# A change to a kernel

A Trainium2 kernel in raw Bass. Each change is traced through the code before it is run; then its result is given, and at the end why.

## The inputs

From the reference program:

~~~python
kernel_name = 'mk_adaln_d1_jaxref_r4_26d60f'
~~~

The reference program's inputs, by name, type and shape:

~~~text
L0_attn_X: float32 [2, 1024, 512]
L0_attn_W_in: float32 [512, 1536]
L0_attn_b_in: float32 [1536]
L0_attn_W_out: float32 [512, 512]
L0_attn_b_out: float32 [512]
L0_attn_gamma: float32 [512]
L0_attn_beta: float32 [512]
L0_ffn_gate_w: float32 [512, 8]
L0_ffn_w_gate: float32 [8, 512, 352]
L0_ffn_w_up: float32 [8, 512, 352]
L0_ffn_w_down: float32 [8, 352, 512]
L0_ffn_sw_gate: float32 [512, 704]
L0_ffn_sw_up: float32 [512, 704]
L0_ffn_sw_down: float32 [704, 512]
L0_c: float32 [2, 512]
L0_wmod: float32 [512, 3072]
~~~

## The kernel

This version passes the check below. Parts that the changes do not touch are left out, as marked.

~~~python
import numpy as np
import concourse.bass as bass
from concourse import mybir
from contextlib import ExitStack
F32, F32R, I32 = mybir.dt.float32, mybir.dt.float32r, mybir.dt.int32
ALU, ACT, AX = mybir.AluOpType, mybir.ActivationFunctionType, mybir.AxisListType
P = 128
B, S, D = 2, 1024, 512
T = B * S
NT = T // P
GT = 4
GN = GT * P
NG = T // GN
DC = D // P
ROT = D // 2
EPS = 1e-5
E, H, HS = 8, 352, 704
SM = [min(P, HS - P * m) for m in range(-(-HS // P))]
RM = [min(P, H - P * m) for m in range(-(-H // P))]
NS, NR = len(SM), len(RM)
CT = 5
CAP = CT * P
# ... lines 23 to 28 stand in the diff
WEIGHTS = ["sa", "ca", "K", "V", "ga", "sb", "cb", "gb", "Q", "O"]
PIECES = [(w, h) for w in WEIGHTS for h in range(2)]
PIECES += [(w, k) for k in range(DC) for w in ("sgate", "sup")]
PIECES += [("sdown", k) for k in range(NS // 2)]
MODS = [w for w in WEIGHTS if w in MOD]
EARLY = 8
SPLITS = [p for p in PIECES if p[0] not in MOD]
def build(nc, X, W_in, b_in, W_out, b_out, gamma, beta, gate_w, w_gate, w_up, w_down,
          sw_gate, sw_up, sw_down, c, wmod, cos_t, sin_t, out):
    def dram(name, shape, dt=F32):
        return nc.dram_tensor(name, shape, dt, kind="Internal").ap()
    mod_d = dram("mod_d", [B, 6 * D])
# ... lines 41 to 47 stand in the diff
        def sem(name):
            return ctx.enter_context(nc.semaphore(name))
        def region(stack):
            return lambda name, shape, dt=F32: stack.enter_context(nc.sbuf_tensor(name, shape, dt))
        sb = region(ctx)
        with ExitStack() as r_phase:
            al = region(r_phase)
            ew0 = al("ew0", [P, 2, EW], F32R)
            ht0 = al("ht0", [P, 2, DC, CAP], F32R)
            picked = al("picked", [P, CT, D])
        with ExitStack() as start:
            al = region(start)
            al("xt_head", [P, NG // 2, 2 * DC * GN])
            early = al("early", [P, EARLY, 2 * D])
        xt = sb("xt", [P, NG, 2, DC, GN], F32R)
        with ExitStack() as a1_phase:
            al = region(a1_phase)
            wkv = al("wkv", [P, 2, 2, DC, D], F32R)
            cos = al("cos", [P, S])
            sin = al("sin", [P, S])
            sq = al("sq", [P, 2, GN])
        with ExitStack() as r_phase:
            ew1 = region(r_phase)("ew1", [P, 2, EW], F32R)
        sgu = sb("sgu", [P, 2, DC, 2 * HS], F32R)
        UP_LAST, UP_COL = HS, HS + SM[-1]
        bc_s = sb("bc_s", [P, B, D])
        bc_c = sb("bc_c", [P, B, D])
        bc_ga = sb("bc_ga", [P, B, D])
        bc_gb = sb("bc_gb", [P, B, D])
        bout, mabs = bc_gb[:, 0, :], bc_gb[0:B, 1, :]
        ident = sb("ident", [P, P])
        ones = sb("ones", [P, P])
        upper = sb("upper", [P, P])
        nhalf = sb("nhalf", [P, 2 * GT])
        cT = sb("cT", [P, DC, B])
        scT = sb("scT", [P, DC, B])
        gb_col = sb("gb_col", [P, 2, DC])
        b_col = sb("b_col", [P, 3, DC])
        a_part = sb("a_part", [P, NG, DC])
        a_col = sb("a_col", [P, B, 2, DC])
        st6 = sb("st6", [P, GT, 6])
        mv = sb("mv", [P, GT, 2])
        ve = sb("ve", [P, GT])
        rs = sb("rs", [P, GT])
        nrm = sb("nrm", [P, GT, 2])
        rnm = sb("rnm", [P, GT, 2])
        wtok = sb("wtok", [P, GT])
        gw = sb("gw", [P, DC, E])
        lg = sb("lg", [P, NT, E])
        cntf = sb("cntf", [P, 2])
        loops = sb("loops", [P, 1], I32)
        gi = sb("gi", [P, 2, CT], I32)
# ... lines 100 to 105 stand in the diff
                al1 = region(a1_phase)
                rows1 = al1("rows1", [P, GT, D])
                rk = al1("rk", [P, 2, GN])
                rv = al1("rv", [P, 2, GN])
            wq = al("wq", [P, 2, DC, D], F32R)
            with ExitStack() as a1_phase:
                al1 = region(a1_phase)
# ... lines 113 to 115 left out
            wo = al("wo", [P, 2, DC, D], F32R)
            with ExitStack() as a1_phase:
                al1 = region(a1_phase)
                atmp = al1("atmp", [P, 2, GN])
                kt = al1("kt", [P, 2, DC, GN])
                v03 = al1("v03", [P, GN])
                mrow = al1("mrow", [B, D])
            qa = al("qa", [P, 2, DC, GN], F32R)
# ... lines 124 to 129 stand in the diff
            with ExitStack() as r_phase:
                al2 = region(r_phase)
                gtR = al2("gtR", [P, 2, NR, CAP], F32R)
                y = al2("y", [P, CT, D])
                gsel = al2("gsel", [P, CT, D])
                ht1 = al2("ht1", [P, 2, DC, CAP], F32R)
            sd = al("sd", [P, 2, NS, D], F32R)
            gtS = al("gtS", [P, 2, NS, GN], F32R)
            xrow = al("xrow", [P, 2, D])
            srow = al("srow", [P, 2, D])
            with ExitStack() as routing:
                al2 = region(routing)
                iota8 = al2("iota8", [P, NT, E])
                sc = al2("sc", [P, NT, E])
                eq = al2("eq", [P, NT, E])
                oh = al2("oh", [P, 2, NT, E])
                both = al2("both", [P, NT, E])
# ... lines 147 to 162 stand in the diff
        a1_rows = (rows, rows1)
        ygate = bc_gb
        bank = [ctx.enter_context(nc.psum_tensor(f"bank{i}", [P, GN], F32)) for i in range(8)]
        T_BANKS, KV_BANKS, NORM_BANK, W_BANK = (0, 1), (2, 3, 4, 5), 6, 7
        GATE_BANKS, UP_BANKS, DOWN_BANKS, RT_BANKS = (2, 4), (3, 5), (6, 7), (0, 1)
        Q_BANKS, Y_BANKS, LG_BANK, FIRST_BANKS = (2, 3, 4), (6, 7, 0, 5), 1, (2, 3, 4, 5)
        def t2_bank(g, k):
            if g == NG - 1:
                return bank[Y_BANKS[k]]
            return bank[Q_BANKS[(DC * (g + 2) + 1 + k) % 3] if k < 2 else Y_BANKS[k]]
        def s_down_bank(t):
            return bank[(6, 7, 0)[t % 3] if t < NT - GT else (6, 7)[t % 2]]
# ... lines 175 to 193 left out
        w_mm, a_done, a_ready = sem("w_mm"), sem("a_done"), sem("a_ready")
        q_mm, qa_hi, qa_lo, y_mm = sem("q_mm"), sem("qa_hi"), sem("qa_lo"), sem("y_mm")
        base_in = [sem(f"base_in{j}") for j in range(GT)]
        x2_ready, h2_half, h2_ready = sem("x2_ready"), sem("h2_half"), sem("h2_ready")
# ... lines 198 to 204 stand in the diff
        slots_ready, loops_ready, cols_ready = sem("slots_ready"), sem("loops_ready"), sem("cols_ready")
        s_gu_mm, s_silu, s_mul, s_hi, s_lo = sem("s_gu_mm"), sem("s_silu"), sem("s_mul"), sem("s_hi"), sem("s_lo")
        s_down_mm, s_row = sem("s_down_mm"), sem("s_row")
        x2_in = [sem(f"x2_in{i}") for i in range(2)]
# ... lines 209 to 211 left out
        gi_ready, si_ready, picked_in = sem("gi_ready"), sem("si_ready"), sem("picked_in")
# ... lines 213 to 235 left out
        def split_views(n, part):
            w, h = PIECES[n]
            src = piece_slot(n)
            if w in ("sgate", "sup"):
                if w == "sgate":
                    return [(sgu[:, part, h, 0:HS], src[:, 0:HS])]
                full = HS - SM[-1]
                return [(sgu[:, part, h, UP_LAST:UP_COL], src[:, full:HS]), (sgu[:, part, h, UP_COL:], src[:, 0:full])]
            if w == "sdown":
                return [(sd[0:SM[m], part, m, :], src[0:SM[m], (m % 2) * D:(m % 2 + 1) * D]) for m in (2 * h, 2 * h + 1)]
            ks = slice(2 * h, 2 * h + 2)
            src = src.rearrange("p (k n) -> p k n", k=2)
            if w == "O":
                return [(wo[:, part, ks, :], src)]
            dst = wq[:, part, ks, :] if w == "Q" else wkv[:, part, w == "V", ks, :]
            return [(dst[:, :, 0:ROT].rearrange("p k (two f) -> p k two f", two=2),
                     src[:, :, 0:ROT].rearrange("p k (f two) -> p k two f", two=2)),
# ... lines 253 to 255 left out
        def _(sp):
            def load_piece(n):
# ... lines 258 to 271 left out
                if w == "sdown":
                    at = 2 * h * P
# ... lines 274 to 277 left out
                    else:
                        sp.dma_start(dst[:, 0, :], sw_down[at:at + P, :]).then_inc(piece_in[n % 2], 16)
                        sp.dma_start(dst[0:SM[-1], 1, :], sw_down[at + P:HS, :]).then_inc(piece_in[n % 2], 16)
# ... lines 281 to 286 left out
                else:
                    col = D * ("Q", "K", "V").index(w) if w in "QKV" else D * MOD.index(w)
# ... lines 289 to 299 left out
            def store_mod(i):
                col = D * MOD.index(MODS[i])
                sp.wait_ge(mod_row, i - 1)
                sp.dma_start(mod_d[:, col:col + D], mrow[:, :]).then_inc(mod_out, 16)
            def spread_mod(i):
                w = MODS[i]
                col = D * MOD.index(w)
# ... lines 307 to 313 left out
                sp.dma_start(dst[:, :, :], mod_d[:, col:col + D].partition_broadcast(P)).then_inc(bc_in[i], 16)
# ... lines 315 to 373 left out
            for g in range(NG):
# ... lines 375 to 380 left out
                for j in range(GT):
# ... lines 382 to 384 left out
                    sp.wait_ge(h2_ready, t + 1)
                    sp.dma_start(tile_rows(h2_d, t), hx[:, j, :]).then_inc(h2_out[j], 16)
                if g == 0:
# ... lines 388 to 395 stand in the diff
                sp.wait_ge(x2_out[t % GT], 16 * (t // GT + 1))
                sp.dma_start(xrow[:, t % 2, :], tile_rows(x2_d, t)).then_inc(x2_in[t % 2], 16)
            def store_s(t):
# ... lines 399 to 402 left out
            def load_expert(w, par, pieces=range(3)):
                e = w % E if isinstance(w, int) else sp.snap(w % E)
                before = None if isinstance(w, int) else [sp.snap(3 * w + q - 1) for q in range(3)]
                for q in pieces:
# ... lines 407 to 411 left out
                    if q < 2:
                        src = (w_gate, w_up)[q][bass.ds(e, 1), :, :].rearrange("e (k p) n -> p (e k) n", p=P)
                        dst = ewst[:, slot, 0:DC * H].rearrange("p (k n) -> p k n", k=DC)
                        sp.dma_start(dst, src).then_inc(ew_in[q], 16)
                    else:
                        full = H // P
                        dst = ewst[:, slot, 0:full * D].rearrange("p (k n) -> p k n", k=full)
                        src = w_down[bass.ds(e, 1), 0:full * P, :].rearrange("e (k p) n -> p (e k) n", p=P)
                        sp.dma_start(dst, src).then_inc(ew_in[q], 16)
                        sp.dma_start(ewst[0:RM[-1], slot, full * D:NR * D],
                                     w_down[bass.ds(e, 1), full * P:H, :].rearrange("e p n -> p (e n)"))\
                            .then_inc(ew_in[q], 16)
            sp.wait_ge(t2_lo, NT)
            sp.wait_ge(lg_mm, NG)
            load_x2(0)
# ... lines 427 to 434 stand in the diff
                    load_expert(0, 0, (2,))
                store_s(t)
            sp.wait_ge(loops_ready, 1)
# ... lines 438 to 442 left out
        def _(pool):
            steps = [0]
            def link(ins):
                steps[0] += 1
                ins.then_inc(pool_step, 1)
                pool.wait_ge(pool_step, steps[0])
            for i, begun in enumerate((added, y_ready, down_mm, r_lo, r_mul)):
# ... lines 450 to 453 left out
            pool.affine_select(out=ident[:, :], in_=ident[:, :], compare_op=ALU.not_equal, fill=1.0,
                               base=0, pattern=[[-1, P]], channel_multiplier=1).then_inc(consts, 1)
            pool.wait_ge(consts, 3)
            pool.affine_select(out=upper[:, :], in_=ones[:, :], compare_op=ALU.is_gt, fill=0.0,
                               base=0, pattern=[[1, P]], channel_multiplier=-1).then_inc(consts, 1)
# ... lines 459 to 463 left out
            def add_bias(g, j):
# ... lines 465 to 467 left out
                pool.tensor_tensor(hb_slot(g, j), hx[:, j, :], bout, ALU.add).then_inc(h_read, 1)
            def finish_base(g, j):
                row = a1_rows[g % 2][:, j, :]
                pool.wait_ge(h_read, GT * g + j + 1)
                link(pool.tensor_tensor(hb_slot(g, j), hb_slot(g, j), bc_ga[:, g // (NG // B), :], ALU.mult))
                pool.tensor_tensor(row, row, hb_slot(g, j), ALU.add).then_inc(base_ready, 1)
# ... lines 474 to 486 left out
            def turn_v(g):
                at = slice((g * GN) % S, (g * GN) % S + GN)
# ... lines 489 to 492 left out
                pool.tensor_tensor(rv[:, 0, :], even, cos[:, at], ALU.mult)
                link(pool.tensor_tensor(rv[:, 1, :], odd, sin[:, at], ALU.mult))
                pool.tensor_tensor(even, even, sin[:, at], ALU.mult)
                link(pool.tensor_tensor(odd, odd, cos[:, at], ALU.mult))
                link(pool.tensor_tensor(odd, even, odd, ALU.add))
                pool.tensor_tensor(even, rv[:, 0, :], rv[:, 1, :], ALU.subtract).then_inc(v_turned, 1)
            def token_weights(g):
# ... lines 500 to 503 left out
                pool.tensor_tensor(wtok[:, :], rnm[:, :, 0], rnm[:, :, 1], ALU.mult).then_inc(w_ready, 1)
            def split_kv_lo(n):
                arrived(pool, n)
                pool.wait_ge(hi_done, SPLITS.index(PIECES[n]) + 1)
                for (dst, src), (hi, _) in zip(split_views(n, 1), split_views(n, 0)):
                    last = pool.tensor_tensor(dst, src, hi.bitcast(F32), ALU.subtract)
# ... lines 510 to 532 left out
            for g in range(NG):
                norm_power(2 * NG + g)
                for j in range(GT):
                    pool.wait_ge(h2_half, GT * g + j + 1)
# ... lines 537 to 554 stand in the diff
                if not isinstance(w, int) or w:
                    pool.wait_ge(rt_mm, CT * w)
                pool.nop(nofuse=True)
                for j in range(CT):
                    pool.indirect_dma_start(out=picked[:, j, :], out_offset=None, in_=h2_d,
# ... lines 560 to 566 stand in the diff
                    pool.nop(nofuse=True)
                    pool.indirect_dma_start(out=out, out_offset=bass.IndirectOffsetOnAxis(ap=si[:, par, j:j + 1], axis=0),
                                            in_=y[:, j, :], in_offset=None, compute_op=ALU.add).then_inc(y_out, 16)
                pool.wait_ge(y_out, 16 * CT * (u + 1))
                pool.nop(nofuse=True).then_inc(added, 1)
            pool.wait_ge(cols_ready, 1)
            pool.wait_ge(s_gu_mm, NS * NG)
            for j in range(GT):
                pool.wait_ge(h2_out[j], 16 * NG)
# ... lines 576 to 587 left out
        def _(act):
# ... lines 589 to 594 left out
            def transposed(g):
                for k in range(DC):
# ... lines 597 to 600 left out
                    src = bank[T_BANKS[k % 2]][:, :]
                    nc.scalar.activation(atmp[:, k % 2, :], src, ACT.Identity,
                                         bias=gb_col[:, 1, k:k + 1], scale=gb_col[:, 0, k:k + 1])
                    nc.scalar.activation(xt[:, g, 0, k, :], src, ACT.Identity, bias=gb_col[:, 1, k:k + 1],
                                         scale=gb_col[:, 0, k:k + 1]).then_inc(t_hi, 1)
            def copy_kv(g, n):
# ... lines 607 to 614 left out
                src = bank[KV_BANKS[n % 4]][:, :]
# ... lines 616 to 640 left out
            def scaled_q(g):
                b = g // 2
                act.wait_ge(a_ready, b + 1)
                for m in range(DC):
# ... lines 645 to 654 left out
                    col = dict(bias=a_col[:, b, 1, m:m + 1], scale=a_col[:, b, 0, m:m + 1])
                    nc.scalar.activation(tmp[:, m, :], src, ACT.Identity, **col)
                    nc.scalar.activation(qa[:, 0, m, :], src, ACT.Identity, **col).then_inc(qa_hi, 1)
            def transposed2(g):
                for k in range(DC):
                    n = DC * g + k
                    act.wait_ge(t2_mm, n + 1)
# ... lines 662 to 665 left out
                    nc.scalar.activation(xt[:, g, 0, k, :], src, ACT.Copy).then_inc(t2_hi, 1)
            def s_silu_of(g, m):
                n = NS * g + m
                r = SM[m]
                act.wait_ge(s_gu_mm, n + 1)
                if n >= 3:
                    act.wait_ge(s_lo, n - 2)
                nc.scalar.activation(gbuf[n % 3][0:r, :], bank[GATE_BANKS[m % 2]][0:r, :], ACT.Silu).then_inc(s_silu, 1)
# ... lines 674 to 692 left out
            def expert_hi(w, par, q):
# ... lines 694 to 696 left out
                if not isinstance(w, int):
                    act.wait_ge(down_mm, CT * (w - 1) + 1)
# ... lines 699 to 705 left out
            def picked_hi(w, par, steps):
                for s in steps:
                    act.wait_ge(rt_mm, CT * w + s + 1)
# ... lines 709 to 714 left out
            def select_gb(u, par, j):
                if j == 0:
                    act.wait_ge(wc_ready, u + 1)
                    act.wait_ge(y_ready, CT * u + 1)
# ... lines 719 to 727 left out
            def r_hi_of(u, par, c):
# ... lines 729 to 731 left out
                if c == 0:
                    act.wait_ge(down_mm, CT * u + 1)
# ... lines 734 to 779 left out
        def _(dve):
            steps = [0]
            def link(ins):
                steps[0] += 1
                ins.then_inc(dve_step, 1)
                dve.wait_ge(dve_step, steps[0])
            def split_lo(n):
# ... lines 787 to 790 left out
                for (dst, src), (hi, _) in zip(split_views(n, 1), his):
                    last = dve.tensor_tensor(dst, src, hi.bitcast(F32), ALU.subtract)
# ... lines 793 to 826 left out
            def first_norm(g):
# ... lines 828 to 838 left out
                for j in range(GT):
                    last = dve.tensor_tensor(hx[:, j, :], hx[:, j, :], bc_c[:, b, :], ALU.mult)
                link(last)
                for j in range(GT):
                    dve.tensor_tensor(hx[:, j, :], hx[:, j, :], bc_s[:, b, :], ALU.add).then_inc(h_ready, 1)
# ... lines 844 to 851 left out
            def transposed_lo(g):
                for k in range(DC):
                    dve.wait_ge(t_hi, DC * g + k + 1)
                    dve.tensor_tensor(xt[:, g, 1, k, :], atmp[:, k % 2, :], xt[:, g, 0, k, :].bitcast(F32),
                                      ALU.subtract).then_inc(t_lo, 1)
            def turn_k(g):
                at = slice((g * GN) % S, (g * GN) % S + GN)
# ... lines 859 to 866 left out
            def product(g, m):
# ... lines 868 to 872 left out
                dve.tensor_tensor(k, k, kv_slot(g, 1, m), ALU.mult).then_inc(prod, 1)
            def sum_products(g):
                dve.wait_ge(w_mm, g + 1)
                dve.wait_ge(prod, DC * (g + 1))
                for m in range(DC):
                    weighted = kv_slot(g, 0, m)
                    dve.tensor_tensor_reduce(out=weighted, in0=weighted,
                                             in1=bank[W_BANK][:, :], scale=1.0, scalar=0.0, op0=ALU.mult,
                                             op1=ALU.add, accum_out=a_part[:, g, m:m + 1]).then_inc(a_done, 1)
            def finish_a(b):
# ... lines 883 to 886 left out
                dve.tensor_tensor(a_col[:, b, 1, :], a_col[:, b, 0, :], b_col[:, 2, :], ALU.mult).then_inc(a_ready, 1)
            def first_vectors(b):
                dve.wait_ge(first_mm, 2 * b + 1)
                dve.tensor_copy(bc_s[:, b, :], bank[FIRST_BANKS[2 * b]][:, :]).then_inc(first_read, 1)
                dve.wait_ge(first_mm, 2 * b + 2)
                dve.tensor_scalar_add(bc_c[:, b, :], bank[FIRST_BANKS[2 * b + 1]][:, :], 1.0).then_inc(first_read, 1)
# ... lines 893 to 902 left out
            for g in range(NG):
# ... lines 904 to 926 left out
                dve.tensor_copy(nrm[:, :, :], bank[NORM_BANK][:, 0:2 * GT].rearrange("p (t k) -> p t k", k=2))\
# ... lines 928 to 934 left out
            def qa_lo_parts(g):
                for m in range(DC):
                    dve.wait_ge(qa_hi, DC * g + m + 1)
                    dve.tensor_tensor(qa[:, 1, m, :], tmp[:, m, :], qa[:, 0, m, :].bitcast(F32), ALU.subtract)\
                        .then_inc(qa_lo, 1)
            def residual(g):
                for j in range(GT):
                    t = GT * g + j
                    dve.wait_ge(y_mm, t + 1)
                    link(dve.tensor_tensor(ygate[:, j % 2, :], bank[Y_BANKS[t % GT]][:, :], bc_ga[:, g // (NG // B), :],
                                           ALU.mult))
                    dve.wait_ge(base_in[j], 16 * (g + 1))
                    dve.tensor_tensor(rows[:, j, :], rows[:, j, :], ygate[:, j % 2, :], ALU.add).then_inc(x2_ready, 1)
                dve.wait_ge(x2_ready, GT * (g + 1))
                statistics(rows)
            def ffn_norm(g):
                dve.wait_ge(rs_ready, 2 * NG + g + 1)
                if g:
                    dve.wait_ge(t2_mm, DC * g)
                    for j in range(GT):
                        dve.wait_ge(h2_out[j], 16 * g)
# ... lines 956 to 958 left out
                for j in range(GT):
                    dve.tensor_tensor(hx[:, j, :], hx[:, j, :], bc_c[:, g // (NG // B), :], ALU.mult)\
                        .then_inc(h2_half, 1)
            def transposed2_lo(g):
                for k in range(DC):
# ... lines 964 to 969 stand in the diff
                dve.wait_ge(s_silu, n + 1)
                up = bank[GATE_BANKS[m % 2]][r:P, :] if r == P // 2 else bank[UP_BANKS[m % 2]][0:r, :]
                dve.tensor_tensor(gbuf[n % 3][0:r, :], gbuf[n % 3][0:r, :], up, ALU.mult)\
                    .then_inc(s_mul, 1)
            def s_lo_of(g, m):
# ... lines 975 to 977 left out
                dve.tensor_tensor(gtS[0:r, 1, m, :], gbuf[n % 3][0:r, :], gtS[0:r, 0, m, :].bitcast(F32), ALU.subtract)\
                    .then_inc(s_lo, 1)
            def shared(g):
                for m in range(NS):
                    if g == 0 and m == 4:
                        transposed2_lo(NG - 1)
                    s_mul_of(g, m)
                    if m:
# ... lines 986 to 991 stand in the diff
                for j in tiles:
                    t = GT * g + j
                    dve.wait_ge(s_down_mm, t + 1)
                    link(dve.tensor_tensor(srow[:, t % 2, :], s_down_bank(t)[:, :], bc_gb[:, b, :], ALU.mult))
                    dve.wait_ge(x2_in[t % 2], 16 * (t // 2 + 1))
                    dve.tensor_tensor(xrow[:, t % 2, :], xrow[:, t % 2, :], srow[:, t % 2, :], ALU.add).then_inc(s_row, 1)
            full_e = [P, NT, E]
            def gate_scores():
                dve.wait_ge(lg_mm, NG)
                link(dve.tensor_copy(lg[:, :, :], bank[LG_BANK][:, 0:NT * E].rearrange("p (t e) -> p t e", e=E)))
                link(dve.tensor_reduce(mx[:, 0, :, 0], lg[:, :, :], AX.X, ALU.max))
                dve.tensor_tensor(sc[:, :, :], lg[:, :, :], mx[:, 0, :, :].to_broadcast(full_e), ALU.subtract)\
                    .then_inc(lg_ready, 1)
            def highest_score():
                dve.wait_ge(exp_ready, 1)
                dve.wait_ge(tab_ready, 1)
                link(dve.tensor_reduce(mx[:, 0, :, 0], sc[:, :, :], AX.X, ALU.add))
                link(dve.reciprocal(mx[:, 1, :, 0], mx[:, 0, :, 0]))
                link(dve.tensor_tensor(sc[:, :, :], sc[:, :, :], mx[:, 1, :, :].to_broadcast(full_e), ALU.mult))
                top(0)
                link(dve.scalar_tensor_tensor(sc[:, :, :], oh[:, 0, :, :], -2.0, sc[:, :, :], ALU.mult, ALU.add))
            def second_score():
                top(1)
                dve.tensor_tensor(both[:, :, :], oh[:, 0, :, :], oh[:, 1, :, :], ALU.add).then_inc(both_ready, 1)
            def top(k):
                link(dve.tensor_reduce(wt[:, k, :, 0], sc[:, :, :], AX.X, ALU.max))
                link(dve.tensor_tensor(eq[:, :, :], sc[:, :, :], wt[:, k, :, :].to_broadcast(full_e), ALU.is_equal))
                link(dve.tensor_tensor(eq[:, :, :], eq[:, :, :], iota8[:, :, :], ALU.mult))
                link(dve.tensor_reduce(ix[:, k, :, 0], eq[:, :, :], AX.X, ALU.min))
                link(dve.tensor_tensor(oh[:, k, :, :], iota8[:, :, :], ix[:, k, :, :].to_broadcast(full_e), ALU.is_equal))
            def slots():
                dve.wait_ge(rank_mm, 1)
                src = bank[LG_BANK][:, NT * E:3 * NT * E].rearrange("p (i t e) -> p i t e", i=2, e=E)
                dve.tensor_copy(within[:, :, :], src[:, 0, :, :])
                link(dve.tensor_copy(upto[:, 0, :, :], src[:, 1, :, :]))
                dve.tensor_copy(upto[:, 1, :, :], upto[:, 0, :, :]).then_inc(rank_read, 1)
                dve.wait_ge(rank_read, 1)
                at, step = 1, 1
                while step < NT:
                    dve.tensor_copy(upto[:, 3 - at, 0:step, :], upto[:, at, 0:step, :])
                    link(dve.tensor_tensor(upto[:, 3 - at, step:NT, :], upto[:, at, step:NT, :],
                                           upto[:, at, 0:NT - step, :], ALU.add))
                    at, step = 3 - at, 2 * step
                link(dve.tensor_reduce(cntf[:, 0:1], upto[:, at, NT - 1, :], AX.X, ALU.max))
                link(dve.tensor_single_scalar(cntf[:, 1:2], cntf[:, 0:1], float(CAP), ALU.is_gt))
                for r in range(2, ROUNDS):
                    link(dve.scalar_tensor_tensor(cntf[:, 1:2], cntf[:, 0:1], float(CAP * r), cntf[:, 1:2], ALU.is_gt, ALU.add))
                link(dve.tensor_scalar(cntf[:, 1:2], cntf[:, 1:2], E / 2, E / 2, ALU.mult, ALU.add))
                dve.tensor_copy(loops[:, :], cntf[:, 1:2]).then_inc(loops_ready, 1)
                link(dve.tensor_tensor(upto[:, 0, :, :], upto[:, at, :, :], upto[:, 0, :, :], ALU.subtract))
                link(dve.tensor_tensor(within[:, :, :], within[:, :, :], upto[:, 0, :, :], ALU.add))
                for k in range(2):
                    link(dve.tensor_tensor(upto[:, 1 + k, :, :], oh[:, k, :, :], within[:, :, :], ALU.mult))
                    link(dve.tensor_reduce(rr[:, k, :, 0], upto[:, 1 + k, :, :], AX.X, ALU.add))
                def flat(a):
                    return a[:, :, :, :].rearrange("p k t o -> p (k t o)")
                link(dve.tensor_single_scalar(flat(rd), flat(rr), float(CAP), ALU.is_ge))
                for r in range(2, ROUNDS):
                    link(dve.scalar_tensor_tensor(flat(rd), flat(rr), float(CAP * r), flat(rd), ALU.is_ge, ALU.add))
                link(dve.scalar_tensor_tensor(flat(rr), flat(rd), -float(CAP), flat(rr), ALU.mult, ALU.add))
                link(dve.tensor_single_scalar(flat(qq), flat(rr), float(P), ALU.is_ge))
                for r in range(2, CT):
                    link(dve.scalar_tensor_tensor(flat(qq), flat(rr), float(P * r), flat(qq), ALU.is_ge, ALU.add))
                link(dve.scalar_tensor_tensor(flat(rr), flat(qq), -float(P), flat(rr), ALU.mult, ALU.add))
# ... lines 1056 to 1070 stand in the diff
                slot = (par + q) % 2
                dve.wait_ge(ew_hi, 3 * w + q + 1)
                parts = [(P, lo, hi, 0)]
                if q == 2:
                    full = H // P * D
                    parts = [(P, lo, lo + full, 0), (RM[-1], lo + full, hi, full)]
                for r, a, z, at in parts:
                    last = dve.tensor_tensor(ew[par][0:r, 1, a:z], ewst[0:r, slot, at:at + z - a],
                                             ew[par][0:r, 0, a:z].bitcast(F32), ALU.subtract)
                last.then_inc(ew_lo, 1)
            def picked_lo(w, par, steps):
                for s in steps:
                    dve.wait_ge(rt_hi, CT * w + s + 1)
                    src = bank[RT_BANKS[(par + s) % 2]][:, :]
                    at = (slice(s, s + 1), slice(0, GN)) if s < DC else (slice(0, DC), slice(GN, CAP))
                    src = src.rearrange("p (k t) -> p k t", k=1 if s < DC else DC)
                    dve.tensor_tensor(ht[par][:, 1, at[0], at[1]], src, ht[par][:, 0, at[0], at[1]].bitcast(F32),
                                      ALU.subtract).then_inc(rt_lo, 1)
            def turn_columns(w, par):
                dve.tensor_copy(wc[:, par, :, :], w01[:, :, bass.ds(w * CT, CT)]).then_inc(wc_ready, 1)
            def select_gb(u, par, j):
                dve.wait_ge(gs_ready, CT * u + j + 1)
                dve.scalar_tensor_tensor(gsel[:, j, :], bc_gb[:, 0, :], wc[:, par, 0, j:j + 1], gsel[:, j, :],
                                         ALU.mult, ALU.add).then_inc(gsel_ready, 1)
            def r_mul_of(u, c):
# ... lines 1096 to 1098 left out
                dve.tensor_tensor(gbuf[c % 3][0:r, 0:HALF], gbuf[c % 3][0:r, 0:HALF], bank[UP_BANKS[c % 2]][0:r, 0:HALF], ALU.mult)\
                    .then_inc(r_mul, 1)
            def r_lo_of(u, c):
                half, m = divmod(c, NR)
                r, at = RM[m], slice(half * HALF, (half + 1) * HALF)
                dve.wait_ge(r_hi, 2 * NR * u + c + 1)
                dve.tensor_tensor(gtR[0:r, 1, m, at], gbuf[c % 3][0:r, 0:HALF], gtR[0:r, 0, m, at].bitcast(F32), ALU.subtract)\
                    .then_inc(r_lo, 1)
            def expert_rows(u, j, par):
                dve.wait_ge(down_mm, CT * u + j + 1 + 1)
                dve.wait_ge(gsel_ready, CT * u + j + 1)
                if j == 0:
                    dve.wait_ge(added, u + 1)
                dve.tensor_tensor(y[:, j, :], bank[DOWN_BANKS[(par + j) % 2]][:, :], gsel[:, j, :], ALU.mult)\
# ... lines 1113 to 1127 left out
            dve.wait_ge(bc_in[5], 16)
            highest_score()
            shared_rows(0)
            second_score()
# ... lines 1132 to 1140 stand in the diff
            expert_lo(0, 0, 2)
            shared_rows(3, (0, 1))
            picked_lo(0, 0, range(CT))
            shared_rows(3, (2, 3))
# ... lines 1145 to 1149 left out
            with dve.Fori(0, n) as i:
                for par in range(2):
# ... lines 1152 to 1167 left out
                    for j in range(CT):
                        expert_rows(u, j, par)
        @block.tensor
        def _(pe):
            def product3(dst, a, b, first, last):
                nc.tensor.matmul(dst, a[0], b[0], start=first, stop=False)
                nc.tensor.matmul(dst, a[0], b[1], start=False, stop=False)
                return nc.tensor.matmul(dst, a[1], b[0], start=False, stop=last)
            def spread_matmul(b, i):
                for h in range(2):
                    n = PIECES.index((MODS[i], h))
                    arrived(pe, n)
                    for k in range(2):
                        last = nc.tensor.matmul(bank[FIRST_BANKS[2 * b + i]][:, :],
# ... lines 1182 to 1239 left out
            def q_matmul(g, chunks=range(DC)):
                for m in chunks:
# ... lines 1242 to 1244 left out
                    for k in range(DC):
                        last = product3(bank[Q_BANKS[n % 3]][:, :], [wq[:, s, k, m * P:(m + 1) * P] for s in range(2)],
                                        [xt[:, g, s, k, :] for s in range(2)], k == 0, k == DC - 1)
# ... lines 1248 to 1278 left out
            def shared_gate_up(g, chunks=range(NS)):
                for m in chunks:
                    n, r = NS * g + m, SM[m]
                    if g == 0:
                        pe.wait_ge(t2_hi, (DC * (NG - 1) - 2 if m == 0 else DC * (NG - 1)) if m < NS - 1 else DC * NG)
                    if n >= 2:
                        pe.wait_ge(s_mul, n - 1)
                    if r == P // 2:
                        for k in range(DC):
                            last = product3(bank[GATE_BANKS[m % 2]][:, :], [sgu[:, s, k, m * P:UP_COL] for s in range(2)],
                                            [xt[:, g, s, k, :] for s in range(2)], k == 0, k == DC - 1)
                        last.then_inc(s_gu_mm, 1)
                        continue
                    for i, to in enumerate((GATE_BANKS, UP_BANKS)):
                        for k in range(DC):
                            last = product3(bank[to[m % 2]][0:r, :], [sgu[:, s, k, i * UP_COL + m * P:i * UP_COL + m * P + r]
# ... lines 1295 to 1300 stand in the diff
                        for j in (2 * pair, 2 * pair + 1):
                            t = GT * g + j
                            if chunks[0] == 0 and t >= 3:
                                pe.wait_ge(s_row, t - 2 if t < NT - GT else t - 1)
                            for m in chunks:
                                if j == 0 or m == NS - 1:
                                    pe.wait_ge(s_lo, NS * g + m + 1)
                                r = SM[m]
                                last = product3(s_down_bank(t)[:, :],
                                                [gtS[0:r, s, m, j * P:(j + 1) * P] for s in range(2)],
# ... lines 1311 to 1316 stand in the diff
                        pe.wait_ge(picked_in, 16 * CT * (w + 1))
                    if not isinstance(w, int) or s >= 2:
                        pe.wait_ge(rt_lo, CT * w + s - 1)
                    for i in range(DC):
                        j, k = (i, s) if s < DC else (DC, i)
                        last = nc.tensor.transpose(bank[RT_BANKS[(par + s) % 2]][:, i * P:(i + 1) * P],
                                                   picked[:, j, k * P:(k + 1) * P], ident[:, :])
                    last.then_inc(rt_mm, 1)
            def expert_gate_up(u, par):
                for c in range(2 * NR):
                    half, m = divmod(c, NR)
                    r, at = RM[m], slice(half * HALF, (half + 1) * HALF)
                    if c == 0:
                        pe.wait_ge(rt_lo, CT * u + CT)
                        pe.wait_ge(ew_lo, 3 * u + 2)
                    pe.wait_ge(r_mul, 2 * NR * u + max(c - 1, 0) + 1)
                    for i, to in enumerate((GATE_BANKS, UP_BANKS)):
                        for k in range(DC):
                            col = (i * DC + k) * H + m * P
                            last = product3(bank[to[c % 2]][0:r, 0:HALF], [ew[par][:, s, col:col + r] for s in range(2)],
                                            [ht[par][:, s, k, at] for s in range(2)], k == 0, k == DC - 1)
                    last.then_inc(gu_mm, 1)
                    turn_rows(u + 1, 1 - par, ROWS_AT[c])
            def expert_down(u, par):
                pe.wait_ge(ew_lo, 3 * u + 3)
                for j in range(CT):
# ... lines 1343 to 1346 left out
                    pe.wait_ge(y_ready, CT * u + max(j - 1, 0) + 1)
                    for m in range(NR):
                        r, col = RM[m], 2 * DC * H + m * D
                        last = product3(bank[DOWN_BANKS[(par + j) % 2]][:, :],
                                        [gtR[0:r, s, m, j * P:(j + 1) * P] for s in range(2)],
                                        [ew[par][0:r, s, col:col + D] for s in range(2)], m == 0, m == NR - 1)
                    last.then_inc(down_mm, 1)
            def y_matmul(g):
                for pair in range(GT // 2):
                    for chunks in (range(DC - 1), range(DC - 1, DC)):
                        for j in (2 * pair, 2 * pair + 1):
# ... lines 1358 to 1369 left out
            def transposes2(g):
                pe.wait_ge(h2_ready, GT * (g + 1))
                for k in range(DC):
# ... lines 1373 to 1381 left out
                    last.then_inc(t2_mm, 1)
            def gate_logits(g):
                pe.wait_ge(t2_hi, DC * (g + 1))
                for j in range(GT):
                    t = GT * g + j
                    for k in range(DC):
                        last = nc.tensor.matmul(bank[LG_BANK][:, t * E:(t + 1) * E], tmp[:, k, j * P:(j + 1) * P],
# ... lines 1389 to 1408 left out
            for g in range(NG):
# ... lines 1410 to 1413 left out
                if g == 1:
                    pe.wait_ge(both_ready, 1)
                    for i, lhs in enumerate((upper, ones)):
                        last = nc.tensor.matmul(bank[LG_BANK][:, (1 + i) * NT * E:(2 + i) * NT * E], lhs[:, :],
                                                both[:, :, :].rearrange("p t e -> p (t e)"), start=True, stop=True)
                    last.then_inc(rank_mm, 1)
# ... lines 1420 to 1426 stand in the diff
            n = nc.tensor.value_load(loops[0:1, 0:1], min_val=E // 2, max_val=ROUNDS * E // 2)
            with pe.Fori(0, n) as i:
                for par in range(2):
# ... lines 1430 to 1435 left out
def rotary_tables():
    inv = np.float32(1.0) / np.float32(10000.0) ** (np.arange(0, ROT, 2, dtype=np.float32) / np.float32(ROT))
    angle = (np.arange(S, dtype=np.float32)[:, None] * inv[None, :].astype(np.float32)).T
    return np.ascontiguousarray(np.cos(angle)), np.ascontiguousarray(np.sin(angle))
def kernel(**inputs):
# ... lines 1441 to 1448 left out
    for name in _INS:
        a = np.asarray(inputs[name])
        give("in_" + name, a.reshape(T, D) if name == 'L0_attn_X' else a)
    for name, a in zip(("cos_table", "sin_table"), rotary_tables()):
        give(name, a)
    args.append(nc.dram_tensor("out_rows", (T + CAP, D), F32, kind="ExternalOutput").ap())
    build(nc, *args)
    r = run(nc, [arrays], core_ids=[0])
    return r.results[0]["out_rows"][:T].reshape(B, S, D)
~~~

## The check

Each version is built for the chip and then run in the instruction-level simulator with its race detector on. The run must end, and the outputs must be finite and agree with the reference within bounds. A version can fail by a data race, a semaphore race, a deadlock, NaN or inf, wrong values, a read of memory that it has not written, or a refusal by the build. The simulator fills memory that was never written with NaN and refuses most reads of bytes that still belong to an earlier tile. The race detector takes semaphore waits and drains, with what follows from them, as order. Queue order serves between TensorE's matmuls and transposes, except in the row-tile case below; on another engine it does not order a compute instruction's write after an earlier compute instruction's read, whatever the distance. It also counts as data races, when nothing orders them, two engines on one PSUM bank and 32-partition quadrant, reads included; two matmuls from different row tiles of one tiling mode into one bank and quadrant; and two Pool instructions in which different Q7 cores both read or both write the same 16 partitions, the cores being counted from each operand's start partition. A wait on an engine's compute instruction covers its earlier compute instructions. Most reads of SBUF or PSUM bytes last written under another tensor's name are refused, padding included.

## Change 1, to the kernel above

~~~diff
--- before.py
+++ after.py
@@ -23,6 +23,8 @@
 ROUNDS = -(-T // CAP)
 COLS = ROUNDS * E * CT
 TCOLS = COLS + 2 * CT
+PAIRS = 2 * NT
+HOTS = 3
 HALF = CAP // 2
 EW = 2 * DC * H + NR * D
 MOD = ["sa", "ca", "ga", "sb", "cb", "gb"]
@@ -41,7 +43,6 @@
     base_d = dram("base_d", [T, D])
     x2_d = dram("x2_d", [T, D])
     h2_d = dram("h2_d", [T, D])
-    slot_d = dram("slot_d", [P * COLS, 2], I32)
     ctx = ExitStack()
     with ctx:
         ctx.enter_context(nc.allow_non_contiguous_dma(reason="vectors of a few hundred values"))
@@ -100,6 +101,11 @@
         si = sb("si", [P, 2, CT], I32)
         wc = sb("wc", [P, 2, 2, CT])
         begin = sb("begin", [P, 5])
+        wt = sb("wt", [P, 2, NT, 1])
+        rr = sb("rr", [P, 2, NT, 1])
+        sl = sb("sl", [P, 2, NT, 1])
+        wt_hi = sb("wt_hi", [P, 2, NT, 1], F32R)
+        wt_lo = sb("wt_lo", [P, 2, NT, 1])
         with ExitStack() as a_phase:
             al = region(a_phase)
             with ExitStack() as a1_phase:
@@ -124,6 +130,12 @@
             tmp = al("tmp", [P, DC, GN])
             stage = al("stage", [P, 2, 2 * D])
             rows = al("rows", [P, GT, D])
+            with ExitStack() as one_hot_phase:
+                al2 = region(one_hot_phase)
+                hot_row = al2("hot_row", [P, HOTS, P], F32R)
+                hot_col = al2("hot_col", [P, HOTS, 3, COLS], F32R)
+                iota_c = al2("iota_c", [P, COLS])
+                id1 = al2("id1", [P, NT])
             hx = al("hx", [P, GT, D])
         with ExitStack() as s_phase:
             al = region(s_phase)
@@ -147,16 +159,12 @@
                 within = al2("within", [P, NT, E])
                 upto = al2("upto", [P, 3, NT, E])
                 mx = al2("mx", [P, 2, NT, 1])
-                wt = al2("wt", [P, 2, NT, 1])
                 ix = al2("ix", [P, 2, NT, 1])
-                rr = al2("rr", [P, 2, NT, 1])
                 rd = al2("rd", [P, 2, NT, 1])
                 qq = al2("qq", [P, 2, NT, 1])
-                sl = al2("sl", [P, 2, NT, 1])
-                sidx = al2("sidx", [P, 2 * NT], I32)
-                rec = al2("rec", [P, 2, NT, 2], I32)
             ewst = al("ewst", [P, 2, NR * D])
-            tab = al("tab", [P, TCOLS, 2], I32)
+            tab = al("tab", [P, TCOLS], I32)
+            idf = al("idf", [P, TCOLS])
             w01 = al("w01", [P, 2, TCOLS])
             gidx = al("gidx", [P, TCOLS], I32)
         gbuf = [a[:, 0, :] for a in (bc_s, bc_c, bc_ga)]
@@ -198,7 +206,7 @@
         x2_out = [sem(f"x2_out{j}") for j in range(GT)]
         h2_out = [sem(f"h2_out{j}") for j in range(GT)]
         t2_mm, t2_hi, t2_lo, lg_mm = sem("t2_mm"), sem("t2_hi"), sem("t2_lo"), sem("lg_mm")
-        slot0_out, slot_out, tab_in = sem("slot0_out"), sem("slot_out"), sem("tab_in")
+        hot_ready, hot_mm = sem("hot_ready"), sem("hot_mm")
         pad_in, tab_ready = sem("pad_in"), sem("tab_ready")
         lg_ready, exp_ready = sem("lg_ready"), sem("exp_ready")
         both_ready, rank_mm, rank_read = sem("both_ready"), sem("rank_mm"), sem("rank_read")
@@ -388,8 +396,6 @@
                     sp.dma_start(out[T:T + CAP, :], X[0:CAP, :]).then_inc(pad_in, 16)
             load_piece(30)
             spread_mod(5)
-            sp.wait_ge(tab_ready, 1)
-            sp.dma_start(slot_d.rearrange("(p c) two -> p c two", p=P), tab[:, 0:COLS, :]).then_inc(slot0_out, 16)
             def load_x2(t):
                 if t >= 2:
                     sp.wait_ge(s_out[t % 2], 16 * (t // 2))
@@ -427,8 +433,7 @@
             load_x2(1)
             for t in range(NT):
                 if t == 2 * GT:
-                    sp.wait_ge(slot_out, 16 * 2 * NT)
-                    sp.dma_start(tab[:, 0:COLS, :], slot_d.rearrange("(p c) two -> p c two", p=P)).then_inc(tab_in, 16)
+                    sp.wait_ge(slots_ready, 1)
                     sp.wait_ge(lo_done, len(SPLITS))
                     load_expert(0, 0, (0, 1))
                 if t == 3 * GT:
@@ -537,18 +542,17 @@
                     pool.tensor_tensor(hx[:, j, :], hx[:, j, :], bc_s[:, g // 2, :], ALU.add).then_inc(h2_ready, 1)
             for j in range(GT):
                 pool.wait_ge(x2_out[j], 16 * NG)
+                pool.wait_ge(h2_out[j], 16 * NG)
+            pool.wait_ge(t2_mm, NT)
             pool.wait_ge(lo_done, len(SPLITS))
-            pool.iota(tab[:, :, 0], pattern=[[0, TCOLS // CT], [P, CT]], base=T, channel_multiplier=1)
-            pool.memset(tab[:, :, 1], 0)
-            pool.iota(rec[:, :, :, 0], pattern=[[0, 2], [P, NT]], base=0, channel_multiplier=1)
+            pool.iota(tab[:, :], pattern=[[0, TCOLS // CT], [P, CT]], base=T + 1, channel_multiplier=1)
+            pool.iota(iota_c[:, :], pattern=[[1, COLS]], base=0, channel_multiplier=0,
+                      allow_small_or_imprecise_dtypes=True)
+            pool.iota(id1[:, :], pattern=[[P, NT]], base=1, channel_multiplier=1,
+                      allow_small_or_imprecise_dtypes=True)
             pool.iota(iota8[:, :, :], pattern=[[0, NT], [1, E]], base=-E, channel_multiplier=0,
                       allow_small_or_imprecise_dtypes=True)
             pool.drain().then_inc(tab_ready, 1)
-            pool.wait_ge(slots_ready, 1)
-            pool.wait_ge(slot0_out, 16)
-            for n in range(2 * NT):
-                pool.indirect_dma_start(out=slot_d, out_offset=bass.IndirectOffsetOnAxis(ap=sidx[:, n:n + 1], axis=0),
-                                        in_=rec[:, n // NT, n % NT, :], in_offset=None).then_inc(slot_out, 16)
             def gather(w, par):
                 pool.tensor_copy(gi[:, par, :], gidx[:, bass.ds(w * CT, CT)]).then_inc(gi_ready, 1)
                 pool.wait_ge(gi_ready, w + 1)
@@ -560,7 +564,7 @@
                                             in_offset=bass.IndirectOffsetOnAxis(ap=gi[:, par, j:j + 1], axis=0))\
                         .then_inc(picked_in, 16)
             def scatter(u, par):
-                pool.tensor_copy(si[:, par, :], tab[:, bass.ds(u * CT, CT), 0]).then_inc(si_ready, 1)
+                pool.tensor_copy(si[:, par, :], tab[:, bass.ds(u * CT, CT)]).then_inc(si_ready, 1)
                 pool.wait_ge(si_ready, u + 1)
                 for j in range(CT):
                     pool.wait_ge(y_ready, CT * u + j + 1 + 1)
@@ -964,6 +968,18 @@
                     dve.wait_ge(t2_hi, DC * g + k + 1)
                     dve.tensor_tensor(xt[:, g, 1, k, :], tmp[:, k, :], xt[:, g, 0, k, :].bitcast(F32),
                                       ALU.subtract).then_inc(t2_lo, 1)
+            def one_hots(first, n):
+                for i in range(first, min(first + n, PAIRS)):
+                    k, t, at = i // NT, i % NT, i % HOTS
+                    if i >= HOTS:
+                        dve.wait_ge(hot_mm, i - HOTS + 1)
+                    col = sl[:, k, t, :]
+                    dve.tensor_scalar(hot_row[:, at, :], iota_c[:, 0:P], rr[:, k, t, :], None, ALU.is_equal)
+                    dve.tensor_scalar(hot_col[:, at, 0, :], iota_c[:, :], col, id1[:, t:t + 1], ALU.is_equal, ALU.mult)
+                    dve.tensor_scalar(hot_col[:, at, 1, :], iota_c[:, :], col, wt_hi[:, k, t, :].bitcast(F32),
+                                      ALU.is_equal, ALU.mult)
+                    dve.tensor_scalar(hot_col[:, at, 2, :], iota_c[:, :], col, wt_lo[:, k, t, :],
+                                      ALU.is_equal, ALU.mult).then_inc(hot_ready, 1)
             def s_mul_of(g, m):
                 n = NS * g + m
                 r = SM[m]
@@ -986,6 +1002,12 @@
                         s_lo_of(g, m - 1)
                     if g == 0 and m >= 3:
                         split_lo(25 + m)
+                    if g == 2:
+                        one_hots(HOTS * (m + 1), HOTS)
+                    if g == 3 and m < 2:
+                        one_hots(HOTS * (9 + m), HOTS)
+                    if g == 3 and m == 2:
+                        columns()
                 s_lo_of(g, NS - 1)
             def shared_rows(g, tiles=range(GT)):
                 b = g // (NG // B)
@@ -1056,15 +1078,26 @@
                 link(dve.tensor_scalar(flat(sl), flat(ix), float(CT), float(E * CT), ALU.mult, ALU.add))
                 link(dve.scalar_tensor_tensor(flat(sl), flat(rd), float(E * CT), flat(sl), ALU.mult, ALU.add))
                 link(dve.tensor_tensor(flat(sl), flat(sl), flat(qq), ALU.add))
-                link(dve.scalar_tensor_tensor(flat(sl), flat(rr), float(COLS), flat(sl), ALU.mult, ALU.add))
-                link(dve.tensor_copy(sidx[:, :], flat(sl)))
-                dve.tensor_copy(rec[:, :, :, :].bitcast(F32)[:, :, :, 1], wt[:, :, :, 0]).then_inc(slots_ready, 1)
+                link(dve.tensor_copy(flat(wt_hi), flat(wt)))
+                dve.tensor_tensor(flat(wt_lo), flat(wt), flat(wt_hi).bitcast(F32), ALU.subtract).then_inc(slots_ready, 1)
+                dve.wait_ge(slots_ready, 1)
             def columns():
-                dve.wait_ge(tab_in, 16)
-                bits = tab[:, :, :].bitcast(F32)[:, :, 1]
-                dve.tensor_scalar_min(gidx[:, :], tab[:, :, 0], T - 1)
-                dve.scalar_tensor_tensor(w01[:, 0, :], tab[:, :, 0], float(S), bits, ALU.is_lt, ALU.mult)
-                link(dve.scalar_tensor_tensor(w01[:, 1, :], tab[:, :, 0], float(S), bits, ALU.is_ge, ALU.mult))
+                dve.wait_ge(hot_mm, PAIRS)
+                src = bank[LG_BANK][:, 0:3 * COLS].rearrange("p (i c) -> p i c", i=3)
+                at, more = slice(0, COLS), slice(COLS, TCOLS)
+                wf = w01[:, 1, at]
+                dve.tensor_copy(idf[:, more], tab[:, more])
+                dve.memset(w01[:, :, more], 0.0)
+                dve.tensor_copy(wf, src[:, 1, :])
+                link(dve.tensor_copy(idf[:, at], src[:, 0, :]))
+                link(dve.tensor_tensor(wf, wf, src[:, 2, :], ALU.add))
+                link(dve.scalar_tensor_tensor(w01[:, 0, at], idf[:, at], 0.0, tab[:, at], ALU.is_equal, ALU.mult))
+                link(dve.tensor_tensor(idf[:, at], idf[:, at], w01[:, 0, at], ALU.add))
+                link(dve.tensor_scalar_add(idf[:, :], idf[:, :], -1.0))
+                dve.tensor_copy(tab[:, at], idf[:, at])
+                dve.tensor_scalar_min(gidx[:, :], idf[:, :], float(T - 1))
+                link(dve.scalar_tensor_tensor(w01[:, 0, at], idf[:, at], float(S), wf, ALU.is_lt, ALU.mult))
+                link(dve.scalar_tensor_tensor(wf, idf[:, at], float(S), wf, ALU.is_ge, ALU.mult))
                 dve.drain().then_inc(cols_ready, 1)
             def expert_lo(w, par, q):
                 lo, hi = EW_PART[q]
@@ -1132,9 +1165,12 @@
             shared(1)
             slots()
             shared_rows(1)
+            one_hots(0, HOTS)
             shared(2)
-            shared_rows(2)
-            columns()
+            shared_rows(2, (0, 1))
+            one_hots(HOTS * 7, HOTS)
+            shared_rows(2, (2, 3))
+            one_hots(HOTS * 8, HOTS)
             expert_lo(0, 0, 0)
             expert_lo(0, 0, 1)
             shared(3)
@@ -1295,6 +1331,14 @@
                                                                 for s in range(2)],
                                             [xt[:, g, s, k, :] for s in range(2)], k == 0, k == DC - 1)
                     last.then_inc(s_gu_mm, 1)
+                    if g >= 2:
+                        slot_sums(m if g == 2 else 8 + m)
+            def slot_sums(part):
+                for i in range(HOTS * part, min(HOTS * (part + 1), PAIRS)):
+                    pe.wait_ge(hot_ready, i + 1)
+                    nc.tensor.matmul(bank[LG_BANK][:, 0:3 * COLS], hot_row[:, i % HOTS, :],
+                                     hot_col[:, i % HOTS, :, :].rearrange("p i c -> p (i c)"),
+                                     start=i == 0, stop=i == PAIRS - 1).then_inc(hot_mm, 1)
             def shared_down(g, pairs=range(GT // 2)):
                 for pair in pairs:
                     for chunks in (range(NS - 1), range(NS - 1, NS)):
@@ -1311,6 +1355,8 @@
                                                 [sd[0:r, s, m, :] for s in range(2)], m == 0, m == NS - 1)
                             if chunks[0]:
                                 last.then_inc(s_down_mm, 1)
+                    if g == 2:
+                        slot_sums(6 + pair)
             def turn_rows(w, par, steps):
                 for s in steps:
                     if s == 0:
@@ -1420,7 +1466,7 @@
                 if g + 1 < NG:
                     shared_down(g)
             shared_down(NG - 1, (0,))
-            pe.wait_ge(rank_read, 1)
+            pe.wait_ge(cols_ready, 1)
             turn_rows(0, 0, range(CT))
             shared_down(NG - 1, (1,))
             pe.wait_ge(loops_ready, 1)
~~~

### Trace

1. Hunks in order.
- Constants: PAIRS = 32 and HOTS = 3 are added.
- DRAM: slot_d goes.
- SBUF: wt, rr, sl, wt_hi, wt_lo become persistent. hot_row, hot_col, iota_c, id1 are laid over hx. rec and sidx go, tab shrinks to [P, TCOLS], and idf is new.
- Semaphores: slot0_out, slot_out, tab_in are replaced by hot_ready, hot_mm.
- SP: the store and reload of slot_d go, and load_expert now waits on slots_ready.
- Pool: more waits before the iotas, new iotas, no indirect scatter into slot_d, and the final scatter reads tab in 2-D.
- DVE: one_hots is added and called in shared(2), shared(3) and between row groups. The end of slots changes, columns() is rewritten and moved to shared(3), m == 2.
- PE: slot_sums is called from shared_gate_up and from shared_down(2). turn_rows(0, ...) now waits on cols_ready.

2. Constants. T = 2048, NT = 16, ROUNDS = ceil(2048/640) = 4, COLS = 4*8*5 = 160, TCOLS = 170. The matmul output is 3*160 = 480 fp32, 1920 bytes, inside one 2 KiB PSUM bank. HS = 704, so SM = [128, 128, 128, 128, 128, 64] and NS = 6.

3. Does the one-hot overlay fit the hx bytes? hot_row 1536 + hot_col 3*3*160*4 = 5760 + iota_c 640 + id1 64 = 8000 bytes, under hx's 8192. In the other stack, sd 24576 + gtS 24576 + xrow 4096 + srow 4096 + ewst 12288 + tab 680 + idf 680 + w01 1360 + gidx 680 = 73032. The a-side buffers before hx, wq 16384, wo 16384, qa 16384, tmp 8192, stage 8192, rows 8192, sum to 73728. On the printed lines the two stay apart.

4. Are the old readers of hx finished before iota_c and id1 are written? Pool waits `h2_out[j], 16 * NG` (the stores) and `t2_mm, NT`, where NT = 16 = DC*NG, so the last transposes of hx are counted too. DVE reaches its first one_hots after highest_score, which waits `tab_ready`, signalled by a Pool drain after the iotas. That closes the overlay.

5. Bank 1 (LG_BANK). The first slot sum overwrites columns 0:480, which held logits and ranks. slots() copies the ranks out and ends in `dve.wait_ge(slots_ready, 1)` before one_hots(0, HOTS), and PE waits `hot_ready, i + 1`. The DVE reads are complete by then. RT_BANKS also holds bank 1; `pe.wait_ge(cols_ready, 1)` sits behind a DVE drain after columns(), and that DVE position also lies after shared_rows(2), the last reader of bank 0 (t = 11).

6. Removed SP waits. load_expert(0, 0, (0, 1)) fills ewst; the routing scratch is read by slots(), and slots_ready is its last increment. The values still needed, rr, sl, wt_hi, wt_lo, are persistent now. Closed.

7. Operands. hot_row and hot_col are F32R, both written by DVE tensor_scalar; the scalars are [P, 1] in fp32 for both positions. The matmul has a 128-column stationary and a 480-column moving operand. No illegal operand shows.

8. Ring accounting, DVE side. one_hots(0, 3) makes i = 0..2. In shared(2), `one_hots(HOTS * (m + 1), HOTS)` gives m=0: 3..5, m=1: 6..8, m=2: 9..11, m=3: 12..14, m=4: 15..17, m=5: 18..20. Then HOTS*7: 21..23, HOTS*8: 24..26, and shared(3) gives 27..29 and 30..31. All 32 pairs are produced. Each i >= 3 first waits hot_mm >= i - 2.

9. Ring accounting, PE side. The parts needed are 0..10. shared_gate_up(2) is meant to run parts 0..5, shared_down(2) runs `slot_sums(6 + pair)`, parts 6 and 7, and shared_gate_up(3) starts at 8. Does every m reach the call? The call stands at the end of the loop body, after the second `last.then_inc(s_gu_mm, 1)`. For m = 5, r = 64 and `if r == P // 2:` holds (P // 2 = 64). That branch runs its product3 chain, does `last.then_inc(s_gu_mm, 1)` and then `continue`. The `continue` belongs to `for m in chunks`, since the inner `for k` is already finished. So m = 5 never reaches slot_sums.

10. Is part 5 issued elsewhere? slot_sums is a new name, so every call is in the diff: `m if g == 2 else 8 + m` and `6 + pair` under g == 2. With m limited to 0..4 the parts issued are 0..4, 6, 7, 8..12. Part 5 (i = 15, 16, 17) is never issued. The left-out lines existed before and cannot call it.

11. Run by hand. Parts 0..4 on PE consume i = 0..14: hot_mm reaches 15. DVE at m=4 makes i=15 (needs 13), i=16 (14), i=17 (15); hot_ready = 18. DVE at m=5 of shared(2) issues s_mul_of and s_lo_of(2, 4), then one_hots(18, 3): i = 18 waits `hot_mm >= 16`. hot_mm is 15.

12. Can PE advance it? After gate_up(2) PE enters shared_down(2). For pair 0, the chunk m = 5 waits `s_lo, NS*2 + 5 + 1` = 18. That increment comes from `s_lo_of(g, NS - 1)`, which DVE issues after the blocked one_hots. PE stops there. Even past it, slot_sums(6) starts at i = 18 and waits hot_ready >= 19, which DVE has not reached. DVE waits for PE and PE for DVE.

13. Do other engines raise hot_mm? Only the slot_sums matmul carries `.then_inc(hot_mm, 1)`. The cycle holds on every schedule. Independently, the total of hot_mm could reach only 29, while columns() waits PAIRS = 32.

14. Remaining place: columns() arithmetic. It reads the summed id+1; empty slots get tab = T + 1 + row, and subtracting 1 gives T and up for padding. That is consistent with the old base T, but it is never reached.

15. Weighing. The overlay, the bank reuse and the dropped DMA waits close on printed lines. The skipped call at m = 5 is certain, and nothing before it shows a race or a refusal. The forecast is that the kernel stalls in the third shared group, with DVE on hot_mm >= 16 and PE on s_lo >= 18: a deadlock.

Verdict before the run: it deadlocks (chance of passing: 3 in 100).

### Result

The version deadlocked.

~~~text
DeadlockException: Deadlock detected!
simulate(): machine quiescent with 52 timeline(s) still parked — deadlock:
  core 0 I-1502: parked on SemWait { wait: SyncWait { sync_type: semaphore, id: 203, ant_name: Some("s_gu_mm"), wait_mode: sem_ge_imm, wait_value: Some(19), wait_reg: None }, receive_overhead_ns: 4 }
  core 0 I-2758: parked on SemWait { wait: SyncWait { sync_type: semaphore, id: 192, ant_name: Some("hot_mm"), wait_mode: sem_ge_imm, wait_value: Some(16), wait_reg: None }, receive_overhead_ns: 7 }
  core 0 I-383: parked on SemWait { wait: SyncWait { sync_type: semaphore, id: 209, ant_name: Some("s_row"), wait_mode: sem_ge_imm, wait_value: Some(9), wait_reg: None }, receive_overhead_ns: 0 }
[cut]
~~~

## Trying a fix

Step 9 found it: `continue` skips `slot_sums(5)`. The parked `hot_mm` wait for 16 is DVE's for i = 18. `s_gu_mm` 19 is group 3's first chunk, likely ACT's wait; `s_row` 9 is likely SP's store of tile 8. The early branch needs the same call.

~~~diff
--- before.py
+++ after.py
@@ -1325,4 +1325,6 @@
                                             [xt[:, g, s, k, :] for s in range(2)], k == 0, k == DC - 1)
                         last.then_inc(s_gu_mm, 1)
+                        if g >= 2:
+                            slot_sums(m if g == 2 else 8 + m)
                         continue
                     for i, to in enumerate((GATE_BANKS, UP_BANKS)):
~~~

Part 5 now waits for `hot_ready` 16 to 18, which DVE supplies at m = 4, and brings `hot_mm` to 18 before DVE needs 16 to 18. Parts 0 to 10 then give 32 increments; part 13, at g = 3, is empty. The PE wait comes after `s_gu_mm`, and DVE's work up to m = 4 needs nothing that PE issues behind it, so it adds no cycle. The remaining risk is a fault in the never-reached `columns()` or later code, whose printed links and bounds appear sound. Chance of passing: 86 in 100.

The patched version passed the check.

The run confirms that issuing part 5 in the early branch ends the stall; the patched version was not run on a chip. The patch cures the fault: pairs 15 to 17 are now summed, no order beyond the change's own ring is added, and no overlap or part of the change is given up. The try marked its readings of the waits on `s_gu_mm` and `s_row` as likely. The first fits the printed wait `act.wait_ge(s_gu_mm, n + 1)` in `s_silu_of`, whose call is left out; the second rests on the left-out lines of `store_s`. The patch depends on neither.

## Why change 1 failed

The rule comes from the code: a Python `continue` skips the rest of the loop body, so a call appended at the end is missed by each iteration that takes it. Before the change the same `continue` was harmless, because only the product loop of the full-size chunks and the duplicated increment stood below it. A chip would hang too: the Trainium skill's page "Debugging Trainium Hangs" lists unsatisfiable semaphore waits as a cause.

The trace in hindsight. The forecast was right. Steps 9 to 12 decided it, and they hold. Step 10 infers that left-out lines cannot call the new name, which is sound. Step 12 takes the order of `shared_gate_up` and `shared_down` partly from left-out lines of the PE loop. The shortfall in step 13, 29 against 32, is the same fault and is gone in the patched version. That version's pass also settles, for the checker, the hx overlay, the bank 1 reuse, the dropped SP waits and the `columns()` arithmetic.

To carry over. When a change appends a call to the end of a loop body, look for an earlier `continue` and count the calls per iteration against what the other engine waits for, especially for the odd-sized last chunk.
